# Three-layer edge-message graph network with GRU updates and normalised node outputs

A Trainium2 kernel in raw Bass, and a series of changes to it. Each change is traced through the code, then its result is given.

For each of three layers the kernel walks 208 steps of up to 1024 edges, and a flag loaded at run time chooses a fast or a slow path. On the fast path GPSIMD gathers source rows into `p_src` by indirect DMA, the tensor engine produces edge and node terms in PSUM, and the vector engine adds, clamps and masks them in `both` and folds that into `folds` before `keep` adds the windowed result into `sums`. Nodes are updated in 27 chunks of up to 468, each passing through eight stages, spread over later steps or, for the last chunk, run after the step loop: the gates run on the tensor, scalar and vector engines, and the last layer adds the input rows and normalises. Explicit semaphores such as `joined`, `masked`, `folded`, `kept`, `gru` and `norm` order the engines and the dependent operations within one engine.

## The inputs

The reference program's inputs, by name, type and shape:

~~~text
x: float32 [12500, 64]
src: int32 [212500]
dst: int32 [212500]
edge_attr_16: float32 [212500, 16]
L0_gnn_enc_W: float32 [64, 64]
L0_gnn_enc_b: float32 [64]
L0_gnn_msg_W1: float32 [3, 144, 64]
L0_gnn_msg_b1: float32 [3, 64]
L0_gnn_msg_W2: float32 [3, 64, 64]
L0_gnn_msg_b2: float32 [3, 64]
L0_gnn_gru_Wih: float32 [3, 64, 192]
L0_gnn_gru_Whh: float32 [3, 64, 192]
L0_gnn_gru_bih: float32 [3, 192]
L0_gnn_gru_bhh: float32 [3, 192]
L0_gnn_ro_W1: float32 [64, 64]
L0_gnn_ro_b1: float32 [64]
L0_gnn_ro_W2: float32 [64, 64]
L0_gnn_ro_b2: float32 [64]
~~~

## The kernel

This version passes the check below. Parts that the changes do not touch are left out, as marked.

~~~python
import concourse.bass as bass
from concourse import mybir
from contextlib import ExitStack
F32 = mybir.dt.float32
BF16 = mybir.dt.bfloat16
I32 = mybir.dt.int32
U32 = mybir.dt.uint32
ALU = mybir.AluOpType
ACT = mybir.ActivationFunctionType
AX = mybir.AxisListType
LAYERS = 3
HID = 64
EDGE_DIM = 16
NODES = 12500
EDGES = 212500
EDGE_TILES = 8
STEP = EDGE_TILES * 128
STEPS = -(-EDGES // STEP)
WINDOW = 96
KEDGE = WINDOW + 1 + EDGE_DIM
GROUP = 4
GROUPS = STEPS // GROUP
BLOCKS = 2
RUN = EDGE_TILES // BLOCKS
PAIR = 2 * HID
HOT = WINDOW + 2
LOADS = 16 * (1 + GROUP)
LOOP_STEPS = 8
LOOPS = STEPS // LOOP_STEPS
CHUNK = 468
CPART = CHUNK // 4
CHUNKS = -(-NODES // CHUNK)
LOOPED = CHUNKS - 1
HALF = LOOP_STEPS // 2
NPAD = CHUNKS * CHUNK
NWIN = NPAD + WINDOW
MAX_PASSES = NODES // WINDOW + 1
LAST_NODES = NODES - (CHUNKS - 1) * CHUNK
LAST_PARTS = -(-LAST_NODES // 8) * 2
NLAST = (CHUNKS - 1) * CHUNK + LAST_PARTS * 4
GATHER_SLOTS = LOOP_STEPS
LAST_EDGES = EDGES - (STEPS - 1) * STEP
LAST_TILES = -(-LAST_EDGES // 128)
LAST_ROWS = LAST_EDGES - (LAST_TILES - 1) * 128
assert STEPS == GROUP * GROUPS and LAST_TILES == RUN + 1
SHORT = 16 * (EDGE_TILES - LAST_TILES)
CREDIT = GATHER_SLOTS
ROW_SLOTS = 4
PAIRS = CHUNKS // 2
X_PIECES = [(0, 1), (1, 4), (4, 9), (9, 14)]
ENC_PAIRS = PAIRS + 1
RANGES_AFTER = 10
WEIGHTS = 16
ONES = 6
assert CHUNKS == 2 * PAIRS + 1 and LOOPED == LOOPS
GRU_OPS = 6
NORM_OPS = 9
EPS = 1e-5
def build(nc, io):
    with ExitStack() as ctx:
        def sb(name, shape, dt=F32):
            return ctx.enter_context(nc.sbuf_tensor(name, shape, dt))
        def sem(name):
            return ctx.enter_context(nc.semaphore(name))
        p_tab = [nc.dram_tensor(f"p_tab{l}", [NPAD, HID], F32).ap() for l in range(LAYERS)]
        q_tab = [nc.dram_tensor(f"q_tab{l}", [NWIN, HID], F32).ap() for l in range(LAYERS)]
        rel_tab = nc.dram_tensor("rel_tab", [STEPS // 2, 2 * BLOCKS * 128], F32).ap()
# ... lines 68 to 168 left out
        bank = [ctx.enter_context(nc.psum_tensor(f"bank{i}", [128, 512], F32)) for i in range(5)]
        iota_ps = bank[0][:, 0:WINDOW]
        sum_ps = bank[1]
        zr_ps, n_ps, pq_ps = bank[2], bank[3], bank[4]
        hott_ps = ctx.enter_context(nc.psum_tensor("hott_ps", [128, STEP], BF16))
        pre_ps = [ctx.enter_context(nc.psum_tensor(f"pre_ps{s}", [128, EDGE_TILES, HID], F32)) for s in range(2)]
        edge_ps = [pre_ps[s].rearrange("p g f -> p (g f)") for s in range(2)]
        low_ps, high_ps = (edge_ps[s][:, 0:STEPS] for s in range(2))
        apart_ps = hott_ps[:].bitcast(F32)[:, 0:1]
        node_ps = [bank[0][:, 0:BLOCKS * PAIR], hott_ps[:].bitcast(F32)[:, 0:BLOCKS * PAIR]]
        fold_ps = sum_ps[:, 0:WINDOW]
        spots_ps = sum_ps[:, 256:256 + HOT]
        masks_ps = sum_ps[:, 384:384 + GROUP * 2 * EDGE_TILES]
        count_ps = sum_ps[0:33, 128:128 + WINDOW + 1]
        consts = sem("consts")
        dst_in = sem("dst_in")
        steps_in = sem("steps_in")
        weights_in = sem("weights_in")
        extremes = sem("extremes")
        reduced = sem("reduced")
        ranges_ps = sem("ranges_ps")
        setup = sem("setup")
# ... lines 191 to 209 left out
        hot_t_made = sem("hot_t_made")
        mixed = sem("mixed")
        with_edge = sem("with_edge")
        joined = sem("joined")
        masked = sem("masked")
        folded = sem("folded")
        spread_out = sem("spread_out")
        kept = sem("kept")
        counted = sem("counted")
        in_psum = sem("in_psum")
        masks_in = sem("masks_in")
        enc_in = sem("enc_in")
        x_in = [sem(f"x_in{q}") for q in range(len(X_PIECES))]
        w1_ps = sem("w1_ps")
        w1_sb = sem("w1_sb")
        enc_projected = sem("enc_projected")
        enc_staged = sem("enc_staged")
        stored = [sem(f"stored{s}") for s in range(2)]
        idx_in = [sem(f"idx_in{h}") for h in range(2)]
        edge_in = [sem(f"edge_in{s}") for s in range(2)]
# ... lines 230 to 261 left out
        def done(k):
            return k + (CREDIT + 1)
        def slot_free(k, slots=2):
            return k + (CREDIT + 1 - slots)
        def single_free(k):
            return k + CREDIT
        def arrivals(k, s, each, slots=2):
            return (k - s) * (each // slots) + each
        def cols(c):
            return bass.ds(c * CHUNK, CHUNK)
        def before(l, c):
            return c + l * CHUNKS
        def stored_before(l, c):
            return 32 * (c + CHUNKS * l + ENC_PAIRS // 2)
        def all_stored(eng, l):
            eng.wait_ge(stored[0], 32 * (CHUNKS * l + ENC_PAIRS // 2))
            if l == 0:
                eng.wait_ge(stored[1], 32 * (ENC_PAIRS // 2))
        def enc_rows(table, i):
            rows = table.rearrange("(c p j) f -> p c (j f)", p=CPART, j=4)
            return rows[:, i::ENC_PAIRS]
        def settle(eng):
            eng.sem_inc(pace, 1)
        def load_flags(eng):
            eng.wait_ge(windows, 1)
            return (eng.value_load(flags[0:1, 0:1], min_val=1, max_val=MAX_PASSES),
                    eng.value_load(flags[0:1, 1:2], min_val=0, max_val=STEPS + MAX_PASSES))
        def run_slow(eng, l, passes, lead=None, front=None, back=None, trail=None, chunk_begin=None,
# ... lines 290 to 292 left out
            def part(what, i, k, g, j):
                if what:
                    n = i * LOOP_STEPS + j
                    what(l, n, k + n, (g[0] + n, g[1]), j % GATHER_SLOTS)
            def round_of_steps(i, k, g, first=False, final=False):
                for j in range(LOOP_STEPS):
                    if j + 2 < LOOP_STEPS or not final:
# ... lines 300 to 327 left out
        def chunk_stages(m):
            i, j = m // LOOP_STEPS, m % LOOP_STEPS
            if i == 0:
                return []
            if i < LOOPS - 1:
                return [(i - 1, j)]
            return [(i - 1 + j // HALF, 2 * (j % HALF)), (i - 1 + j // HALF, 2 * (j % HALF) + 1)]
        def last_of(l, c):
            return l * STEPS + (8 * c + 7 if c < LOOPS - 1 else STEPS - HALF - 1 if c == LOOPS - 1 else STEPS - 1)
        def group_bases(eng, kind, g):
            return nc.values_load_multi_w_load_instructions(
                base_i[0:1, GROUP * g:GROUP * (g + 1)], engines=(kind,), min_val=0, max_val=NODES,
                skip_runtime_bounds_check_because="base_i is a destination, at most NODES")[1]
        def parts(c):
            return LAST_PARTS if isinstance(c, int) and c == CHUNKS - 1 else CPART
        def chunk_rows(table, c, n=CPART):
            rows = table.rearrange("(c p j) f -> c p j f", p=CPART, j=4)
            return rows[bass.ds(c, 1), 0:n].rearrange("o p j f -> (o p) j f")
        enc_ps_of = [(sum_ps, zr_ps), (n_ps, pq_ps)]
        def pq_view(ps, n=CPART):
            return ps[0:n, :].rearrange("p (j t f) -> p j t f", j=4, t=2)
        block = ctx.enter_context(nc.Block())
        @block.sync
        def _(sp):
# ... lines 352 to 374 left out
            def lead(l, m, k, g, s):
                if s % HALF == 0:
                    h = s // HALF
                    sp.wait_ge(added, done(k) - (HALF + 1))
                    settle(sp)
                    sp.dma_start(idx[h][:], io["src"][:, bass.ds(m, HALF), :]).then_inc(idx_in[h], 16)
# ... lines 381 to 390 left out
            def end_pass(l, w, k):
                sp.sem_inc(pass_read, 1)
                sp.wait_ge(windows, (passes + 1) * l + w + 2)
                settle(sp)
            def end_passes(l):
                sp.wait_ge(windows, (passes + 1) * (l + 1) + 1)
                settle(sp)
            def chunk_begin(l, c):
                pass
            def chunk_stage(l, j, c, last):
                if l == LAYERS - 1 and j == 2:
                    sp.wait_ge(norm, c * NORM_OPS + 1)
                    settle(sp)
                    sp.dma_start(x_rows[0:parts(c)], chunk_rows(io["x_pad"], c, parts(c))).then_inc(xr_in, 16)
# ... lines 405 to 414 left out
            def group_windows(l, n, g):
                bases = group_bases(sp, mybir.EngineType.SP, g)
                for j in range(GROUP):
                    here = q_tab[l][bass.ds(bases[j], WINDOW), :]
                    pairs = bass.AP(here.tensor, here.offset, [[HID, WINDOW], [1, PAIR]])
                    sp.dma_start(windows_sb[0:WINDOW, GROUP * (n % 2) + j, :], pairs).then_inc(edges_in[n % 2], 16)
            def fast_rows(c):
                if c:
                    sp.wait_ge(norm, (c - 1) * NORM_OPS + 1)
                sp.dma_start(x_rows[0:parts(c)], chunk_rows(io["x_pad"], c, parts(c))).then_inc(xr_in, 16)
            with sp.If(slow == 0):
                for l in range(LAYERS):
# ... lines 427 to 443 left out
        def _(pool):
# ... lines 445 to 460 left out
            pool.dma_start(bias_hzr[:], io["bhh"][0:128, :]).then_inc(weights_in, 16)
            pool.dma_start(bias_in[:], io["bih"][128:192, :]).then_inc(weights_in, 16)
            pool.dma_start(bias_hn[HID:128, :], io["bhh"][128:192, :]).then_inc(weights_in, 16)
            pool.dma_start(ro_w1[HID:128, :], io["ro_W1"]).then_inc(weights_in, 16)
# ... lines 465 to 474 left out
            for n, rows in enumerate(ones):
                if n:
                    pool.wait_ge(cleared, n)
                nc.gpsimd.memset(rows, 1.0).then_inc(cleared, 1)
            nc.gpsimd.memset(state[0:HID, :], 0.0).then_inc(cleared, 1)
            passes, slow = load_flags(pool)
            def lead(l, m, k, g, s):
                h = s // HALF
                if s % HALF == 0:
                    pool.wait_ge(idx_in[h], arrivals(k, s, 16, LOOP_STEPS))
                pool.wait_ge(added, slot_free(k, GATHER_SLOTS))
                settle(pool)
                short = isinstance(m, int) and m == STEPS - 1
# ... lines 488 to 492 left out
            def end_pass(l, w, k):
                pool.wait_ge(added, done(k))
                settle(pool)
                each = 16 * EDGE_TILES * STEPS // GATHER_SLOTS
                pool.inc_swdge_sem(gathered, [each] * (GATHER_SLOTS - 1) + [each - SHORT], mode="sub")
                pool.sem_inc(pass_read, 1)
            with pool.If(slow == 0):
                pool.wait_ge(idx_all_in, 16)
                for l in range(LAYERS):
                    all_stored(pool, l)
                    for m in range(STEPS):
                        k, r = l * STEPS + m, m % ROW_SLOTS
                        if k >= ROW_SLOTS:
                            pool.wait_ge(joined, k - ROW_SLOTS + 1)
                        for t in range(LAST_TILES if m == STEPS - 1 else EDGE_TILES):
                            rows = LAST_ROWS if m == STEPS - 1 and t == LAST_TILES - 1 else 128
                            pool.indirect_dma_start(
                                out=p_src[r][0:rows, t, :], out_offset=None, in_=p_tab[l][0:NODES, :],
                                in_offset=bass.IndirectOffsetOnAxis(ap=idx_all[0:rows, m, t:t + 1], axis=0)).then_inc(gathered[r], 16)
            with pool.Else():
                for l in range(LAYERS):
                    all_stored(pool, l)
                    run_slow(pool, l, passes, lead, end_pass=end_pass)
        @block.tensor
        def _(pe):
# ... lines 518 to 521 left out
            for i in range(ENC_PAIRS):
# ... lines 523 to 531 left out
                if i >= 2:
                    pe.wait_ge(enc_staged, i - 1)
                xv = x_halves[:, cols(i)].rearrange("q (p j) -> q j p", j=4)
                for j in range(4):
# ... lines 536 to 538 left out
                last.then_inc(enc_projected, 1)
            pe.wait_ge(enc_staged, ENC_PAIRS)
            pe.wait_ge(weights_in, 16 * WEIGHTS)
            for l in range(LAYERS):
                if l:
                    pe.wait_ge(vw_sb, l)
                nc.tensor.matmul(zr_ps[:, 0:3 * HID], w2t_b2[:, l, 0:2 * HID], wih[:, l, :], start=True, stop=True)
                nc.tensor.matmul(n_ps[0:HID + 1, 0:3 * HID], w2t_b2[:, l, 2 * HID:], wih[:, l, :], start=True, stop=True).then_inc(vw_ps, 1)
            pe.wait_ge(vw_sb, LAYERS)
            pe.wait_ge(cleared, ONES)
# ... lines 549 to 646 left out
            def fast_chunk(l, c, j):
                n, w, here = before(l, c), 4 * parts(c), slice(c * CHUNK, c * CHUNK + 4 * parts(c))
                if j == 0:
                    if l == 0:
                        nc.tensor.matmul(n_ps[HID:128, 0:w], enc_w[HID:128, :], state[HID:128, here], start=True, stop=True).then_inc(enc_ps, 1)
                        pe.wait_ge(enc_h, c + 1)
                    pe.wait_ge(chunk_in, n + 1)
                    for ps, g in ((zr_ps, 0), (n_ps, 2 * HID)):
                        nc.tensor.matmul(ps[:, 0:w], gate_w[:, l, g:g + 128], state[:, here], start=True, stop=False)
                        end = nc.tensor.matmul(ps[:, 0:w], sum_w[:, l, g:g + 128], chunk_sum[:, 0:w], start=False, stop=True)
                    end.then_inc(gates_ps, 1)
                if j == 3:
                    pe.wait_ge(gru, GRU_OPS * (n + 1))
                    if l < LAYERS - 1:
                        hn = state[:, here].rearrange("q (p j) -> q j p", j=4)
                        for q in range(4):
                            end = nc.tensor.matmul(pq_ps[0:parts(c), q * PAIR:(q + 1) * PAIR], hn[HID:128, q, :],
                                                   w1_nodes[HID:128, l + 1, :], start=True, stop=True)
                        end.then_inc(projected, 1)
                    else:
                        nc.tensor.matmul(zr_ps[0:HID, 0:w], ro_w1[HID:128, :], state[HID:128, here],
                                         start=True, stop=True).then_inc(hid_ps, 1)
                if j == 4 and l == LAYERS - 1:
                    pe.wait_ge(hid_ready, c + 1)
                    hv = hid[:, 0:w].rearrange("q (p j) -> q j p", j=4)
                    for q in range(4):
                        end = nc.tensor.matmul(pq_ps[0:parts(c), q * HID:(q + 1) * HID], hv[:, q, :], ro_w2b[:],
                                               start=True, stop=True)
                    end.then_inc(y_ps, 1)
# ... lines 676 to 702 left out
        def _(act):
# ... lines 704 to 709 left out
            for i in range(ENC_PAIRS):
# ... lines 711 to 713 left out
                for b, ps in enumerate(enc_ps_of[i % 2]):
                    last = nc.scalar.copy(enc_stage[i % 2][:, :, :, 2 * b:2 * b + 2, :].rearrange("p h t j f -> p j h t f"),
                                          ps[0:CPART, :].rearrange("p (j h t f) -> p j h t f", j=2, h=2, t=2))
                last.then_inc(enc_staged, 1)
            act.dma_start(state[HID:128, 0:NPAD], io["x_t"]).then_inc(state_in, 16)
            act.wait_ge(setup, 1)
            for l in range(LAYERS):
                act.wait_ge(vw_ps, l + 1)
                nc.scalar.copy(sum_w[:, l, 0:3 * HID], zr_ps[:, 0:3 * HID])
                nc.scalar.copy(gate_w[WINDOW - HID:HID, l, 0:3 * HID], n_ps[WINDOW - HID:HID, 0:3 * HID])
                nc.scalar.copy(count_w[HID:HID + 1, l, :], n_ps[HID:HID + 1, 0:3 * HID]).then_inc(vw_sb, 1)
            passes, slow = load_flags(act)
            act.wait_ge(cleared, ONES)
            act.wait_ge(bias_ready, 1)
            act.wait_ge(state_in, 16)
            def lead(l, m, k, g, s):
                s = s % 2
                act.wait_ge(flipped, done(k))
                act.wait_ge(combined, slot_free(k))
                nc.scalar.copy(pick[s][0:WINDOW, :], hott_ps[0:WINDOW, :]).then_inc(pick_ready, 1)
            def back(l, m, k, g, s):
                s = s % 2
                act.wait_ge(added, done(k))
                act.wait_ge(scattered, slot_free(k))
                nc.scalar.activation(msg[s][:, :, 0:HID], pre[s][:], ACT.Relu).then_inc(msg_ready, 1)
            def chunk_begin(l, c):
                n, w = before(l, c), 4 * parts(c)
                act.wait_ge(gru, n * GRU_OPS + 1)
                if l:
                    act.wait_ge(h_kept, CHUNKS * l + 1)
                settle(act)
                nc.scalar.copy(chunk[HID:128, 0:w], state[HID:128, bass.ds(c * CHUNK, w)]).then_inc(chunk_h_in, 1)
            def chunk_stage(l, j, c, last):
                n, w = before(l, c), 4 * parts(c)
# ... lines 748 to 751 left out
                if j == 1:
                    act.wait_ge(gates_ps, n + 1)
                    nc.scalar.activation(zr[:, 0:w], zr_ps[:, 0:w], ACT.Sigmoid, bias=bias_zr[:, l:l + 1]).then_inc(zr_ready, 1)
                if j == 2:
                    act.wait_ge(gru, GRU_OPS * n + 4)
                    nc.scalar.activation(n_hi[HID:128, 0:w], npre[:, 0:w], ACT.Tanh, bias=bias_in[:, l:l + 1]).then_inc(n_ready, 1)
                if j == 3 and l < LAYERS - 1:
                    act.wait_ge(gru, GRU_OPS * (n + 1) + 1)
                    settle(act)
                    nc.scalar.copy(state[HID:128, bass.ds(c * CHUNK, w)], h_next[HID:128, 0:w]).then_inc(h_kept, 1)
                if j == 4 and l < LAYERS - 1:
                    act.wait_ge(projected, n + 2)
                    act.wait_ge(stored[0], stored_before(l, c))
                    nc.scalar.copy(stage[0:parts(c)].rearrange("p t j f -> p j t f"), pq_view(pq_ps, parts(c))).then_inc(staged, 1)
                    act.wait_ge(staged, n + 2)
                    act.dma_start(chunk_rows(p_tab[l + 1], c, parts(c)), stage[0:parts(c), 0]).then_inc(stored[0], 16)
                    act.dma_start(chunk_rows(q_tab[l + 1][0:NPAD, :], c, parts(c)), stage[0:parts(c), 1]).then_inc(stored[0], 16)
                if j == 4 and l == LAYERS - 1:
                    act.wait_ge(hid_ps, c + 2)
                    act.wait_ge(norm, c * NORM_OPS + 1)
                    nc.scalar.activation(hid[0:HID, 0:w], zr_ps[0:HID, 0:w], ACT.Relu, bias=ro_b1[:]).then_inc(hid_ready, 1)
                if j == 6 and l == LAYERS - 1:
                    act.wait_ge(norm, c * NORM_OPS + 8)
# ... lines 775 to 784 left out
            def fast_chunk(l, c, j):
                n, w, at = before(l, c), 4 * parts(c), c * CHUNK
                if j == 0:
                    act.wait_ge(kept, last_of(l, c) + 1)
                    nc.scalar.copy(chunk_sum[0:HID, 0:w], sums[0:HID, at + 1:at + 1 + w])
                    nc.scalar.copy(chunk_sum[HID:128, 0:w], sums[HID:128, at:at + w]).then_inc(chunk_in, 1)
                if j == 1:
                    act.wait_ge(gates_ps, n + 1)
                    nc.scalar.activation(zr[:, 0:w], zr_ps[:, 0:w], ACT.Sigmoid, bias=bias_zr[:, l:l + 1]).then_inc(zr_ready, 1)
                if j == 2:
                    act.wait_ge(gru, GRU_OPS * n + 3)
                    nc.scalar.activation(n_ps[HID:128, 0:w], npre[:, 0:w], ACT.Tanh, bias=bias_in[:, l:l + 1]).then_inc(n_ready, 1)
                if j == 4 and l < LAYERS - 1:
                    act.wait_ge(projected, n + 1)
                    act.wait_ge(stored[0], stored_before(l, c))
                    nc.scalar.copy(stage[0:parts(c)].rearrange("p t j f -> p j t f"), pq_view(pq_ps, parts(c))).then_inc(staged, 1)
                    act.wait_ge(staged, n + 1)
                    act.dma_start(chunk_rows(p_tab[l + 1], c, parts(c)), stage[0:parts(c), 0]).then_inc(stored[0], 16)
                    act.dma_start(chunk_rows(q_tab[l + 1][0:NPAD, :], c, parts(c)), stage[0:parts(c), 1]).then_inc(stored[0], 16)
                if j == 4 and l == LAYERS - 1:
                    act.wait_ge(hid_ps, c + 1)
                    nc.scalar.activation(hid[0:HID, 0:w], zr_ps[0:HID, 0:w], ACT.Relu, bias=ro_b1[:]).then_inc(hid_ready, 1)
                if j == 6 and l == LAYERS - 1:
                    act.wait_ge(norm, c * NORM_OPS + 7)
                    nc.scalar.activation(sd[0:parts(c)], veps[0:parts(c)], ACT.Sqrt).then_inc(sd_ready, 1)
                if j == 7 and l == LAYERS - 1:
                    act.wait_ge(norm, (c + 1) * NORM_OPS)
                    if c == CHUNKS - 1:
                        whole = LAST_NODES // 64 * 16
                        rows = io["out"][c * CHUNK:NODES, :].rearrange("(p j) f -> p j f", j=4)
                        act.dma_start(rows[0:whole], y_out[0:whole]).then_inc(out_done, 16)
                        act.dma_start(rows[whole:], y_out[whole:LAST_NODES // 4]).then_inc(out_done, 16)
                    else:
                        act.dma_start(chunk_rows(io["out"][0:(CHUNKS - 1) * CHUNK, :], c), y_out[:]).then_inc(out_done, 16)
            with act.If(slow == 0):
                act.wait_ge(enc_bias, 2)
                for l in range(LAYERS):
                    if l:
                        act.wait_ge(mixed, l * STEPS)
                    row = source[WINDOW:WINDOW + 1, l].rearrange("o t f -> o (t f)").unsqueeze(1)
                    nc.scalar.copy(windows_sb[WINDOW:WINDOW + 1], row.to_broadcast([1, 2 * GROUP, PAIR])).then_inc(bias_rows, 1)
                    for m in range(STEPS):
                        for c, j in chunk_stages(m):
# ... lines 828 to 843 left out
        def _(dve):
# ... lines 845 to 850 left out
            nc.vector.memset(units, 1.0)
            nc.vector.memset(sums[:, ENC_PAIRS * CHUNK:], 0.0).then_inc(sums_clear, 1)
            dve.wait_ge(consts, 2)
            dve.wait_ge(steps_in, 16)
            nc.vector.tensor_reduce(low_high[:, 0, :], dst_steps, AX.X, ALU.min)
            nc.vector.tensor_reduce(low_high[:, 1, :], dst_steps, AX.X, ALU.max).then_inc(extremes, 1)
            dve.wait_ge(extremes, 1)
            steps_on = ident[0:STEPS // 2, 0:STEPS // 2].unsqueeze(2).to_broadcast([STEPS // 2, STEPS // 2, 2])
# ... lines 859 to 864 left out
            nc.vector.tensor_tensor(masks[:, :, 1, :], runs, runs[:, :, 0:1].to_broadcast([128, STEPS * BLOCKS, RUN]),
                                    ALU.subtract).then_inc(prepared, 1)
            dve.wait_ge(first_in, 16)
            nc.vector.tensor_tensor(first_rel.rearrange("p (j e) -> p j e", j=2), first_i.rearrange("p (j e) -> p j e", j=2),
                                    low_high[:, 0, :].unsqueeze(2).to_broadcast([STEPS // 2, 2, BLOCKS * 128]), ALU.subtract).then_inc(first_done, 1)
            dve.wait_ge(prepared, 1)
            whole = masks[:, 0:STEPS * BLOCKS - 1, 1, :]
            nc.vector.tensor_reduce(far[:], whole, AX.XY, ALU.max)
            nc.vector.tensor_reduce(near[:], whole, AX.XY, ALU.min).then_inc(prepared, 1)
            dve.wait_ge(prepared, 2)
            nc.vector.tensor_scalar(apart[:], far[:], 1.0, None, ALU.is_gt)
# ... lines 876 to 879 left out
            def link(op):
                chain[0] += 1
                op.then_inc(setup, 1)
                dve.wait_ge(setup, chain[0])
# ... lines 884 to 917 left out
            def rel_of(m):
                return rel[:, bass.ds(m, 1), :].rearrange("p o g -> p (o g)").unsqueeze(2).to_broadcast([128, EDGE_TILES, WINDOW])
            node = iota_ps.unsqueeze(1).to_broadcast([128, EDGE_TILES, WINDOW])
            def lead(l, m, k, g, s):
                s = s % 2
                dve.wait_ge(flipped, slot_free(k))
                nc.vector.tensor_tensor(hot_t[s][:], rel_of(m), node, ALU.is_equal).then_inc(hot_t_ready, 1)
            def front(l, m, k, g, s):
                s = s % 2
                dve.wait_ge(scattered, slot_free(k))
                nc.vector.tensor_tensor(hot[s][:], rel_of(m), node, ALU.is_equal).then_inc(hot_ready, 1)
# ... lines 929 to 954 left out
            def end_passes(l):
                nc.vector.tensor_tensor(rel[:], dst_i[:], base_all[:].unsqueeze(2).to_broadcast([128, STEPS, EDGE_TILES]), ALU.subtract)
                nc.vector.tensor_copy(start_f[:], base_f).then_inc(window_step, 1)
                nc.vector.tensor_scalar(base_i[:], base_f, float(NODES), None, ALU.min).then_inc(windows, 1)
                dve.wait_ge(windows, (passes + 1) * (l + 1) + 1)
                settle(dve)
            def chunk_begin(l, c):
                w = 4 * parts(c)
                if l == 0:
                    dve.wait_ge(enc_ps, c + 1)
                    nc.vector.tensor_scalar(chunk[HID:128, 0:w], n_ps[HID:128, 0:w], enc_b[HID:128, :], None,
                                            ALU.add).then_inc(enc_h, 1)
            def chunk_stage(l, j, c, last):
                n, w = before(l, c), 4 * parts(c)
                g0 = GRU_OPS * n + 1
                if j == 1:
                    dve.wait_ge(chunk_in, n + 1)
                    dve.wait_ge(summed, done(last))
                    nc.vector.tensor_copy(sums[0:HID + 1, bass.ds(c * CHUNK, w)], zeros[0:HID + 1, 0:w]).then_inc(gru, 1)
                    dve.wait_ge(zr_ready, n + 1)
                    nc.vector.scalar_tensor_tensor(rn[:, 0:w], n_ps[HID:128, 0:w], bias_hn[HID:128, l:l + 1], zr[HID:128, 0:w],
                                                   ALU.add, ALU.mult).then_inc(gru, 1)
                    dve.wait_ge(gru, g0 + 2)
                    nc.vector.tensor_tensor(npre[:, 0:w], n_ps[0:HID, 0:w], rn[:, 0:w], ALU.add).then_inc(gru, 1)
                if j == 2:
                    dve.wait_ge(n_ready, n + 1)
                    nc.vector.tensor_tensor(diff[:, 0:w], chunk[HID:128, 0:w], n_hi[HID:128, 0:w], ALU.subtract).then_inc(gru, 1)
                    dve.wait_ge(gru, g0 + 4)
                    nc.vector.tensor_tensor(zdiff[HID:128, 0:w], zr[0:HID, 0:w], diff[:, 0:w], ALU.mult).then_inc(gru, 1)
                    dve.wait_ge(gru, g0 + 5)
                    if l < LAYERS - 1:
                        dve.wait_ge(projected, n + 1)
                        dve.wait_ge(h_kept, n + 1)
                    else:
                        dve.wait_ge(hid_ps, c + 1)
                    nc.vector.tensor_tensor(h_next[HID:128, 0:w], n_hi[HID:128, 0:w], zdiff[HID:128, 0:w], ALU.add).then_inc(gru, 1)
                if j == 5 and l == LAYERS - 1:
                    n0, p = c * NORM_OPS + 1, parts(c)
                    dve.wait_ge(y_ps, c + 1)
                    dve.wait_ge(xr_in, c * 16 + 16)
                    nc.vector.tensor_tensor(y[0:p], pq_ps[0:p, 0:4 * HID].rearrange("p (j f) -> p j f", j=4), x_rows[0:p], ALU.add).then_inc(norm, 1)
                    dve.wait_ge(norm, n0 + 1)
                    nc.vector.tensor_reduce(ysum[0:p], y[0:p], AX.X, ALU.add).then_inc(norm, 1)
                    dve.wait_ge(norm, n0 + 2)
                    nc.vector.tensor_scalar(ymean[0:p], ysum[0:p], 1.0 / HID, None, ALU.mult).then_inc(norm, 1)
                    dve.wait_ge(norm, n0 + 3)
                    nc.vector.tensor_tensor(yc[0:p], y[0:p], ymean[0:p].unsqueeze(2).to_broadcast([p, 4, HID]), ALU.subtract).then_inc(norm, 1)
                    dve.wait_ge(norm, n0 + 4)
                    nc.vector.tensor_tensor(ysq[0:p], yc[0:p], yc[0:p], ALU.mult).then_inc(norm, 1)
                    dve.wait_ge(norm, n0 + 5)
                    nc.vector.tensor_reduce(vsum[0:p], ysq[0:p], AX.X, ALU.add).then_inc(norm, 1)
                    dve.wait_ge(norm, n0 + 6)
                    nc.vector.tensor_scalar(veps[0:p], vsum[0:p], 1.0 / HID, EPS, ALU.mult, ALU.add).then_inc(norm, 1)
                if j == 6 and l == LAYERS - 1:
                    n0, p = c * NORM_OPS + 1, parts(c)
                    dve.wait_ge(sd_ready, c + 1)
                    nc.vector.reciprocal(rstd[0:p], sd[0:p]).then_inc(norm, 1)
                    dve.wait_ge(norm, n0 + 8)
                    dve.wait_ge(out_done, c * 16 + 16)
                    nc.vector.tensor_tensor(y_out[0:p], yc[0:p], rstd[0:p].unsqueeze(2).to_broadcast([p, 4, HID]), ALU.mult).then_inc(norm, 1)
            def make_hot(n):
                g = n % GROUPS
                first = rel_first[:, GROUP * g:GROUP * (g + 1), :].rearrange("p s b -> p (s b)").unsqueeze(2).to_broadcast([128, GROUP * BLOCKS, HOT])
                nc.vector.tensor_tensor(hot_all[n % 2][:], first, spots_ps.unsqueeze(1).to_broadcast([128, GROUP * BLOCKS, HOT]), ALU.is_equal)
                if n < GROUPS:
                    runs = masks[:, GROUP * BLOCKS * g:GROUP * BLOCKS * (g + 1)].rearrange("p b j g -> p (b j) g")
                    nc.vector.tensor_reduce(run_counts[:], runs, AX.X, ALU.add).then_inc(counted, 1)
                    dve.wait_ge(counted, n + 1)
                    nc.vector.tensor_copy(counts[n % 2][:, :, 32], run_counts[:])
            def make_hot_t(n):
                rows = hot_rows[n % 2][0:WINDOW, :]
                dve.wait_ge(rows_in[n % 2], 16 * (n // 2 + 1))
                nc.vector.tensor_scalar(rows, rows, row_f[0:WINDOW, 0:1], None, ALU.is_equal).then_inc(hot_t_made, 1)
            def landed(k):
                m, l = k % STEPS, k // STEPS
                full = l * (STEPS // ROW_SLOTS) + m // ROW_SLOTS + 1
                short = l + (m == STEPS - 1) if m % ROW_SLOTS == (STEPS - 1) % ROW_SLOTS else 0
                return 16 * (EDGE_TILES * full - (EDGE_TILES - LAST_TILES) * short)
            def edge_sums(k):
                m, r = k % STEPS, k % ROW_SLOTS
                rows = p_src[r].rearrange("p t f -> p (t f)")
                dve.wait_ge(gathered[r], landed(k))
                dve.wait_ge(mixed, k + 1)
                nc.vector.tensor_tensor(rows, edge_ps[k % 2], rows, ALU.add).then_inc(with_edge, 1)
                five = [128, BLOCKS, 2, RUN, HID]
                dve.wait_ge(with_edge, k + 1)
                nc.vector.tensor_tensor(
                    both.rearrange("p (f b j g) -> p b j g f", b=BLOCKS, j=2, g=RUN),
                    rows.rearrange("p (b g f) -> p b g f", b=BLOCKS, g=RUN).unsqueeze(2).to_broadcast(five),
                    node_ps[k % 2].rearrange("p (b j f) -> p b j f", b=BLOCKS, j=2).unsqueeze(3).to_broadcast(five), ALU.add).then_inc(joined, 1)
            def drop_masked(k):
                m = k % STEPS
                dve.wait_ge(joined, k + 1)
                if k % GROUP == 0:
                    group_masks = masks[:, BLOCKS * m:BLOCKS * (m + GROUP)].rearrange("p b j g -> p (b j g)")
                    nc.vector.tensor_copy(masks_ps, group_masks).then_inc(masks_in, 1)
                    dve.wait_ge(masks_in, k // GROUP + 1)
                runs = both.rearrange("p (f e) -> p f e", f=HID)
                edge_masks = masks_ps[:, k % GROUP * 2 * EDGE_TILES:(k % GROUP + 1) * 2 * EDGE_TILES].unsqueeze(1).to_broadcast([128, HID, 2 * EDGE_TILES])
                nc.vector.scalar_tensor_tensor(runs, runs, 0.0, edge_masks, ALU.max, ALU.mult).then_inc(masked, 1)
            def fold(k):
                dve.wait_ge(masked, k + 1)
                nc.vector.tensor_reduce(folds[:].rearrange("p b (j f) -> p (b j) f", j=2), both.rearrange("p (f e g) -> p e f g", g=RUN, f=HID),
                                        AX.X, ALU.add).then_inc(folded, 1)
            def keep(k, base):
                dve.wait_ge(spread_out, k + 1)
                if k < STEPS:
                    here = bass.ds(base, WINDOW + 1)
                    nc.vector.tensor_tensor(state[32:33, here], count_ps[32:33, :], state[32:33, here], ALU.add)
                here = bass.ds(base + 1, WINDOW)
                nc.vector.tensor_tensor(sums[:, here], fold_ps, sums[:, here], ALU.add).then_inc(kept, 1)
            def fast_chunk(l, c, j):
                n, w, here = before(l, c), 4 * parts(c), slice(c * CHUNK, c * CHUNK + 4 * parts(c))
                g0 = GRU_OPS * n
                if j == 0 and l == 0:
                    dve.wait_ge(enc_ps, c + 1)
                    nc.vector.tensor_scalar(state[HID:128, here], n_ps[HID:128, 0:w], enc_b[HID:128, :], None,
                                            ALU.add).then_inc(enc_h, 1)
                if j == 1:
                    dve.wait_ge(chunk_in, n + 1)
                    nc.vector.memset(sums[:, c * CHUNK:c * CHUNK + (w if c < CHUNKS - 1 else w + 4)], 0.0).then_inc(gru, 1)
                    dve.wait_ge(zr_ready, n + 1)
                    nc.vector.scalar_tensor_tensor(rn[:, 0:w], n_ps[HID:128, 0:w], bias_hn[HID:128, l:l + 1], zr[HID:128, 0:w],
                                                   ALU.add, ALU.mult).then_inc(gru, 1)
                    dve.wait_ge(gru, g0 + 2)
                    nc.vector.tensor_tensor(npre[:, 0:w], n_ps[0:HID, 0:w], rn[:, 0:w], ALU.add).then_inc(gru, 1)
                if j == 2:
                    dve.wait_ge(n_ready, n + 1)
                    nc.vector.tensor_tensor(n_ps[0:HID, 0:w], state[HID:128, here], n_ps[HID:128, 0:w], ALU.subtract).then_inc(gru, 1)
                    dve.wait_ge(gru, g0 + 4)
                    nc.vector.tensor_tensor(zdiff[HID:128, 0:w], zr[0:HID, 0:w], n_ps[0:HID, 0:w], ALU.mult).then_inc(gru, 1)
                    dve.wait_ge(gru, g0 + 5)
                    nc.vector.tensor_tensor(state[HID:128, here], n_ps[HID:128, 0:w], zdiff[HID:128, 0:w], ALU.add).then_inc(gru, 1)
                if j == 5 and l == LAYERS - 1:
                    n0, p = c * NORM_OPS, parts(c)
                    dve.wait_ge(y_ps, c + 1)
                    dve.wait_ge(xr_in, c * 16 + 16)
                    ys = pq_ps[0:p, 0:4 * HID].rearrange("p (j f) -> p j f", j=4)
                    nc.vector.tensor_tensor(ys, ys, x_rows[0:p], ALU.add).then_inc(norm, 1)
                    dve.wait_ge(norm, n0 + 1)
                    nc.vector.tensor_reduce(ysum[0:p], ys, AX.X, ALU.add).then_inc(norm, 1)
                    dve.wait_ge(norm, n0 + 2)
                    nc.vector.tensor_scalar(ymean[0:p], ysum[0:p], 1.0 / HID, None, ALU.mult).then_inc(norm, 1)
                    dve.wait_ge(norm, n0 + 3)
                    nc.vector.tensor_tensor(yc[0:p], ys, ymean[0:p].unsqueeze(2).to_broadcast([p, 4, HID]), ALU.subtract).then_inc(norm, 1)
                    dve.wait_ge(norm, n0 + 4)
                    nc.vector.tensor_tensor(ysq[0:p], yc[0:p], yc[0:p], ALU.mult).then_inc(norm, 1)
                    dve.wait_ge(norm, n0 + 5)
                    nc.vector.tensor_reduce(vsum[0:p], ysq[0:p], AX.X, ALU.add).then_inc(norm, 1)
                    dve.wait_ge(norm, n0 + 6)
                    nc.vector.tensor_scalar(veps[0:p], vsum[0:p], 1.0 / HID, EPS, ALU.mult, ALU.add).then_inc(norm, 1)
                if j == 6 and l == LAYERS - 1:
                    n0, p = c * NORM_OPS, parts(c)
                    dve.wait_ge(sd_ready, c + 1)
                    nc.vector.reciprocal(rstd[0:p], sd[0:p]).then_inc(norm, 1)
                    dve.wait_ge(norm, n0 + 8)
                    if c:
                        dve.wait_ge(out_done, c * 16)
                    nc.vector.tensor_tensor(y_out[0:p], yc[0:p], rstd[0:p].unsqueeze(2).to_broadcast([p, 4, HID]), ALU.mult).then_inc(norm, 1)
            with dve.If(slow == 0):
                last_masks = masks[:, STEPS * BLOCKS - 1]
                dve.wait_ge(enc_staged, ENC_PAIRS)
                nc.vector.tensor_copy(spots_ps, iota_i[:]).then_inc(in_psum, 1)
                dve.wait_ge(prepared, 4)
                nc.vector.memset(last_masks[:, 0, 1:], 0.0)
                nc.vector.memset(last_masks[:, 1, :], 0.0)
                nc.vector.memset(counts_all[:], 0.0)
                nc.vector.tensor_tensor(rel_first[:], dst_i[:].rearrange("p s (b g) -> p s b g", g=RUN)[:, :, :, 0],
                                        base_all[:].unsqueeze(2).to_broadcast([128, STEPS, BLOCKS]), ALU.subtract).then_inc(prepared, 1)
                dve.wait_ge(prepared, 5)
                dve.wait_ge(in_psum, 1)
                make_hot(0)
                make_hot_t(0)
                dve.wait_ge(cleared, ONES)
                for l in range(LAYERS):
                    bases = None
                    for m in range(STEPS):
                        k = l * STEPS + m
                        edge_sums(k)
                        if m:
                            keep(k - 1, bases[(m - 1) % GROUP])
                        drop_masked(k)
                        if m % GROUP == 1 and k // GROUP + 1 < LAYERS * GROUPS:
                            make_hot(k // GROUP + 1)
                        if m % GROUP == 2 and k // GROUP + 1 < LAYERS * GROUPS:
                            make_hot_t(k // GROUP + 1)
                        fold(k)
                        if m % GROUP == 0:
                            bases = group_bases(dve, mybir.EngineType.DVE, m // GROUP)
                        for c, j in chunk_stages(m):
                            fast_chunk(l, c, j)
                    keep(l * STEPS + STEPS - 1, bases[GROUP - 1])
                    for j in range(LOOP_STEPS):
                        fast_chunk(l, LOOPED, j)
            with dve.Else():
                for credit in (hot_t_ready, hot_ready, added, summed):
                    dve.sem_inc(credit, CREDIT)
                dve.sem_inc(gru, 1)
                dve.sem_inc(norm, 1)
                dve.wait_ge(prepared, 4)
                nc.vector.tensor_tensor(rel[:], dst_i[:], base_all[:].unsqueeze(2).to_broadcast([128, STEPS, EDGE_TILES]), ALU.subtract).then_inc(prepared, 1)
                dve.wait_ge(prepared, 5)
                for l in range(LAYERS):
                    if l:
                        dve.wait_ge(gru, GRU_OPS * CHUNKS * l + 1)
                    run_slow(dve, l, passes, lead, front, back, trail, chunk_begin, chunk_stage, end_pass, end_passes)
def kernel(**inputs):
# ... lines 1162 to 1166 left out
    def pad(v, n, fill=0):
        out = np.full((n,) + v.shape[1:], fill, v.dtype)
        out[:len(v)] = v
        return out
# ... lines 1171 to 1176 left out
    def gates(v):
        return v.reshape(v.shape[:-1] + (3, HID))[..., [1, 0, 2], :].reshape(v.shape)
# ... lines 1179 to 1213 left out
    for name, v in arrays.items():
# ... lines 1215 to 1218 left out
        io[name] = nc.dram_tensor(f"in_{name}", v.shape, dt, kind="ExternalInput").ap()
    io["out"] = nc.dram_tensor("out", (NODES, HID), F32, kind="ExternalOutput").ap()
# ... lines 1221 to 1224 left out
~~~

## The check

Each version is built for the chip and then run in the instruction-level simulator with its race detector on. The run must end, and the outputs must be finite and agree with the reference within bounds. A version can fail by a data race (a PSUM bank conflict among them), a semaphore race, a deadlock, NaN or inf, wrong values, a read of memory that it has not written, or a refusal by the build. The simulator fills memory that was never written with NaN and refuses most reads of bytes that still belong to an earlier tile.

## Change 1, to the kernel above

This one passes the check and is taken as given; a later change starts from it.

~~~diff
--- before.py
+++ after.py
@@ -177,8 +177,6 @@
         apart_ps = hott_ps[:].bitcast(F32)[:, 0:1]
         node_ps = [bank[0][:, 0:BLOCKS * PAIR], hott_ps[:].bitcast(F32)[:, 0:BLOCKS * PAIR]]
         fold_ps = sum_ps[:, 0:WINDOW]
-        spots_ps = sum_ps[:, 256:256 + HOT]
-        masks_ps = sum_ps[:, 384:384 + GROUP * 2 * EDGE_TILES]
         count_ps = sum_ps[0:33, 128:128 + WINDOW + 1]
         consts = sem("consts")
         dst_in = sem("dst_in")
@@ -216,8 +214,6 @@
         spread_out = sem("spread_out")
         kept = sem("kept")
         counted = sem("counted")
-        in_psum = sem("in_psum")
-        masks_in = sem("masks_in")
         enc_in = sem("enc_in")
         x_in = [sem(f"x_in{q}") for q in range(len(X_PIECES))]
         w1_ps = sem("w1_ps")
@@ -793,7 +789,7 @@
                     nc.scalar.activation(zr[:, 0:w], zr_ps[:, 0:w], ACT.Sigmoid, bias=bias_zr[:, l:l + 1]).then_inc(zr_ready, 1)
                 if j == 2:
                     act.wait_ge(gru, GRU_OPS * n + 3)
-                    nc.scalar.activation(n_ps[HID:128, 0:w], npre[:, 0:w], ACT.Tanh, bias=bias_in[:, l:l + 1]).then_inc(n_ready, 1)
+                    nc.scalar.activation(n_hi[HID:128, 0:w], npre[:, 0:w], ACT.Tanh, bias=bias_in[:, l:l + 1]).then_inc(n_ready, 1)
                 if j == 4 and l < LAYERS - 1:
                     act.wait_ge(projected, n + 1)
                     act.wait_ge(stored[0], stored_before(l, c))
@@ -1015,7 +1011,7 @@
             def make_hot(n):
                 g = n % GROUPS
                 first = rel_first[:, GROUP * g:GROUP * (g + 1), :].rearrange("p s b -> p (s b)").unsqueeze(2).to_broadcast([128, GROUP * BLOCKS, HOT])
-                nc.vector.tensor_tensor(hot_all[n % 2][:], first, spots_ps.unsqueeze(1).to_broadcast([128, GROUP * BLOCKS, HOT]), ALU.is_equal)
+                nc.vector.tensor_tensor(hot_all[n % 2][:], first, iota_f[:].unsqueeze(1).to_broadcast([128, GROUP * BLOCKS, HOT]), ALU.is_equal)
                 if n < GROUPS:
                     runs = masks[:, GROUP * BLOCKS * g:GROUP * BLOCKS * (g + 1)].rearrange("p b j g -> p (b j) g")
                     nc.vector.tensor_reduce(run_counts[:], runs, AX.X, ALU.add).then_inc(counted, 1)
@@ -1042,15 +1038,9 @@
                     both.rearrange("p (f b j g) -> p b j g f", b=BLOCKS, j=2, g=RUN),
                     rows.rearrange("p (b g f) -> p b g f", b=BLOCKS, g=RUN).unsqueeze(2).to_broadcast(five),
                     node_ps[k % 2].rearrange("p (b j f) -> p b j f", b=BLOCKS, j=2).unsqueeze(3).to_broadcast(five), ALU.add).then_inc(joined, 1)
-            def drop_masked(k):
-                m = k % STEPS
                 dve.wait_ge(joined, k + 1)
-                if k % GROUP == 0:
-                    group_masks = masks[:, BLOCKS * m:BLOCKS * (m + GROUP)].rearrange("p b j g -> p (b j g)")
-                    nc.vector.tensor_copy(masks_ps, group_masks).then_inc(masks_in, 1)
-                    dve.wait_ge(masks_in, k // GROUP + 1)
                 runs = both.rearrange("p (f e) -> p f e", f=HID)
-                edge_masks = masks_ps[:, k % GROUP * 2 * EDGE_TILES:(k % GROUP + 1) * 2 * EDGE_TILES].unsqueeze(1).to_broadcast([128, HID, 2 * EDGE_TILES])
+                edge_masks = masks[:, BLOCKS * m:BLOCKS * (m + 1)].rearrange("p b j g -> p (b j g)").unsqueeze(1).to_broadcast([128, HID, 2 * EDGE_TILES])
                 nc.vector.scalar_tensor_tensor(runs, runs, 0.0, edge_masks, ALU.max, ALU.mult).then_inc(masked, 1)
             def fold(k):
                 dve.wait_ge(masked, k + 1)
@@ -1080,11 +1070,11 @@
                     nc.vector.tensor_tensor(npre[:, 0:w], n_ps[0:HID, 0:w], rn[:, 0:w], ALU.add).then_inc(gru, 1)
                 if j == 2:
                     dve.wait_ge(n_ready, n + 1)
-                    nc.vector.tensor_tensor(n_ps[0:HID, 0:w], state[HID:128, here], n_ps[HID:128, 0:w], ALU.subtract).then_inc(gru, 1)
+                    nc.vector.tensor_tensor(diff[:, 0:w], state[HID:128, here], n_hi[HID:128, 0:w], ALU.subtract).then_inc(gru, 1)
                     dve.wait_ge(gru, g0 + 4)
-                    nc.vector.tensor_tensor(zdiff[HID:128, 0:w], zr[0:HID, 0:w], n_ps[0:HID, 0:w], ALU.mult).then_inc(gru, 1)
+                    nc.vector.tensor_tensor(zdiff[HID:128, 0:w], zr[0:HID, 0:w], diff[:, 0:w], ALU.mult).then_inc(gru, 1)
                     dve.wait_ge(gru, g0 + 5)
-                    nc.vector.tensor_tensor(state[HID:128, here], n_ps[HID:128, 0:w], zdiff[HID:128, 0:w], ALU.add).then_inc(gru, 1)
+                    nc.vector.tensor_tensor(state[HID:128, here], n_hi[HID:128, 0:w], zdiff[HID:128, 0:w], ALU.add).then_inc(gru, 1)
                 if j == 5 and l == LAYERS - 1:
                     n0, p = c * NORM_OPS, parts(c)
                     dve.wait_ge(y_ps, c + 1)
@@ -1113,8 +1103,6 @@
                     nc.vector.tensor_tensor(y_out[0:p], yc[0:p], rstd[0:p].unsqueeze(2).to_broadcast([p, 4, HID]), ALU.mult).then_inc(norm, 1)
             with dve.If(slow == 0):
                 last_masks = masks[:, STEPS * BLOCKS - 1]
-                dve.wait_ge(enc_staged, ENC_PAIRS)
-                nc.vector.tensor_copy(spots_ps, iota_i[:]).then_inc(in_psum, 1)
                 dve.wait_ge(prepared, 4)
                 nc.vector.memset(last_masks[:, 0, 1:], 0.0)
                 nc.vector.memset(last_masks[:, 1, :], 0.0)
@@ -1122,7 +1110,6 @@
                 nc.vector.tensor_tensor(rel_first[:], dst_i[:].rearrange("p s (b g) -> p s b g", g=RUN)[:, :, :, 0],
                                         base_all[:].unsqueeze(2).to_broadcast([128, STEPS, BLOCKS]), ALU.subtract).then_inc(prepared, 1)
                 dve.wait_ge(prepared, 5)
-                dve.wait_ge(in_psum, 1)
                 make_hot(0)
                 make_hot_t(0)
                 dve.wait_ge(cleared, ONES)
@@ -1133,14 +1120,13 @@
                         edge_sums(k)
                         if m:
                             keep(k - 1, bases[(m - 1) % GROUP])
-                        drop_masked(k)
+                        fold(k)
+                        if m % GROUP == 0:
+                            bases = group_bases(dve, mybir.EngineType.DVE, m // GROUP)
                         if m % GROUP == 1 and k // GROUP + 1 < LAYERS * GROUPS:
                             make_hot(k // GROUP + 1)
                         if m % GROUP == 2 and k // GROUP + 1 < LAYERS * GROUPS:
                             make_hot_t(k // GROUP + 1)
-                        fold(k)
-                        if m % GROUP == 0:
-                            bases = group_bases(dve, mybir.EngineType.DVE, m // GROUP)
                         for c, j in chunk_stages(m):
                             fast_chunk(l, c, j)
                     keep(l * STEPS + STEPS - 1, bases[GROUP - 1])
~~~

## Change 2, on top of change 1

This one passes the check and is taken as given; a later change starts from it.

~~~diff
--- before.py
+++ after.py
@@ -45,7 +45,6 @@
 assert STEPS == GROUP * GROUPS and LAST_TILES == RUN + 1
 SHORT = 16 * (EDGE_TILES - LAST_TILES)
 CREDIT = GATHER_SLOTS
-ROW_SLOTS = 4
 PAIRS = CHUNKS // 2
 X_PIECES = [(0, 1), (1, 4), (4, 9), (9, 14)]
 ENC_PAIRS = PAIRS + 1
@@ -497,9 +496,9 @@
                 for l in range(LAYERS):
                     all_stored(pool, l)
                     for m in range(STEPS):
-                        k, r = l * STEPS + m, m % ROW_SLOTS
-                        if k >= ROW_SLOTS:
-                            pool.wait_ge(joined, k - ROW_SLOTS + 1)
+                        k, r = l * STEPS + m, m % GATHER_SLOTS
+                        if k >= GATHER_SLOTS:
+                            pool.wait_ge(joined, k - GATHER_SLOTS + 1)
                         for t in range(LAST_TILES if m == STEPS - 1 else EDGE_TILES):
                             rows = LAST_ROWS if m == STEPS - 1 and t == LAST_TILES - 1 else 128
                             pool.indirect_dma_start(
@@ -1023,11 +1022,11 @@
                 nc.vector.tensor_scalar(rows, rows, row_f[0:WINDOW, 0:1], None, ALU.is_equal).then_inc(hot_t_made, 1)
             def landed(k):
                 m, l = k % STEPS, k // STEPS
-                full = l * (STEPS // ROW_SLOTS) + m // ROW_SLOTS + 1
-                short = l + (m == STEPS - 1) if m % ROW_SLOTS == (STEPS - 1) % ROW_SLOTS else 0
+                full = l * (STEPS // GATHER_SLOTS) + m // GATHER_SLOTS + 1
+                short = l + (m == STEPS - 1) if m % GATHER_SLOTS == (STEPS - 1) % GATHER_SLOTS else 0
                 return 16 * (EDGE_TILES * full - (EDGE_TILES - LAST_TILES) * short)
             def edge_sums(k):
-                m, r = k % STEPS, k % ROW_SLOTS
+                m, r = k % STEPS, k % GATHER_SLOTS
                 rows = p_src[r].rearrange("p t f -> p (t f)")
                 dve.wait_ge(gathered[r], landed(k))
                 dve.wait_ge(mixed, k + 1)
@@ -1035,16 +1034,16 @@
                 five = [128, BLOCKS, 2, RUN, HID]
                 dve.wait_ge(with_edge, k + 1)
                 nc.vector.tensor_tensor(
-                    both.rearrange("p (f b j g) -> p b j g f", b=BLOCKS, j=2, g=RUN),
+                    both.rearrange("p (b j g f) -> p b j g f", b=BLOCKS, j=2, g=RUN),
                     rows.rearrange("p (b g f) -> p b g f", b=BLOCKS, g=RUN).unsqueeze(2).to_broadcast(five),
                     node_ps[k % 2].rearrange("p (b j f) -> p b j f", b=BLOCKS, j=2).unsqueeze(3).to_broadcast(five), ALU.add).then_inc(joined, 1)
                 dve.wait_ge(joined, k + 1)
-                runs = both.rearrange("p (f e) -> p f e", f=HID)
-                edge_masks = masks[:, BLOCKS * m:BLOCKS * (m + 1)].rearrange("p b j g -> p (b j g)").unsqueeze(1).to_broadcast([128, HID, 2 * EDGE_TILES])
+                runs = both.rearrange("p (e f) -> p e f", f=HID)
+                edge_masks = masks[:, BLOCKS * m:BLOCKS * (m + 1)].rearrange("p b j g -> p (b j g)").unsqueeze(2).to_broadcast([128, 2 * EDGE_TILES, HID])
                 nc.vector.scalar_tensor_tensor(runs, runs, 0.0, edge_masks, ALU.max, ALU.mult).then_inc(masked, 1)
             def fold(k):
                 dve.wait_ge(masked, k + 1)
-                nc.vector.tensor_reduce(folds[:].rearrange("p b (j f) -> p (b j) f", j=2), both.rearrange("p (f e g) -> p e f g", g=RUN, f=HID),
+                nc.vector.tensor_reduce(folds[:].rearrange("p b (j f) -> p (b j) f", j=2), both.rearrange("p (e g f) -> p e f g", g=RUN, f=HID),
                                         AX.X, ALU.add).then_inc(folded, 1)
             def keep(k, base):
                 dve.wait_ge(spread_out, k + 1)
@@ -1079,14 +1078,13 @@
                     n0, p = c * NORM_OPS, parts(c)
                     dve.wait_ge(y_ps, c + 1)
                     dve.wait_ge(xr_in, c * 16 + 16)
-                    ys = pq_ps[0:p, 0:4 * HID].rearrange("p (j f) -> p j f", j=4)
-                    nc.vector.tensor_tensor(ys, ys, x_rows[0:p], ALU.add).then_inc(norm, 1)
+                    nc.vector.tensor_tensor(y[0:p], pq_ps[0:p, 0:4 * HID].rearrange("p (j f) -> p j f", j=4), x_rows[0:p], ALU.add).then_inc(norm, 1)
                     dve.wait_ge(norm, n0 + 1)
-                    nc.vector.tensor_reduce(ysum[0:p], ys, AX.X, ALU.add).then_inc(norm, 1)
+                    nc.vector.tensor_reduce(ysum[0:p], y[0:p], AX.X, ALU.add).then_inc(norm, 1)
                     dve.wait_ge(norm, n0 + 2)
                     nc.vector.tensor_scalar(ymean[0:p], ysum[0:p], 1.0 / HID, None, ALU.mult).then_inc(norm, 1)
                     dve.wait_ge(norm, n0 + 3)
-                    nc.vector.tensor_tensor(yc[0:p], ys, ymean[0:p].unsqueeze(2).to_broadcast([p, 4, HID]), ALU.subtract).then_inc(norm, 1)
+                    nc.vector.tensor_tensor(yc[0:p], y[0:p], ymean[0:p].unsqueeze(2).to_broadcast([p, 4, HID]), ALU.subtract).then_inc(norm, 1)
                     dve.wait_ge(norm, n0 + 4)
                     nc.vector.tensor_tensor(ysq[0:p], yc[0:p], yc[0:p], ALU.mult).then_inc(norm, 1)
                     dve.wait_ge(norm, n0 + 5)
~~~

## Change 3, to the kernel above

~~~diff
--- before.py
+++ after.py
@@ -1122,7 +1122,6 @@
                 nc.vector.tensor_tensor(rel_first[:], dst_i[:].rearrange("p s (b g) -> p s b g", g=RUN)[:, :, :, 0],
                                         base_all[:].unsqueeze(2).to_broadcast([128, STEPS, BLOCKS]), ALU.subtract).then_inc(prepared, 1)
                 dve.wait_ge(prepared, 5)
-                dve.wait_ge(in_psum, 1)
                 make_hot(0)
                 make_hot_t(0)
                 dve.wait_ge(cleared, ONES)
~~~

The vector engine's wait on `in_psum` before `make_hot(0)` is removed, while the copy into `spots_ps` still increments that semaphore. Two things are to be checked: whether the wait for `prepared` at 5 also guarantees that the earlier write of `spots_ps` has completed before `make_hot` reads it, and whether the tensor engine's first use of `sum_ps` in the step loop stays ordered after that write.

On the vector queue, `nc.vector.tensor_copy(spots_ps, iota_i[:]).then_inc(in_psum, 1)` is followed by three memsets and then by the `tensor_tensor` into `rel_first`, which takes `prepared` from 4 to 5. The Trainium skill, in "VectorE: DVE Perf Modes", says that a semaphore or one intervening Vector op removes the stale read after a write on this engine. Here four ops intervene, and `dve.wait_ge(prepared, 5)` holds the queue until the last of them has finished. The copy is therefore complete and `in_psum` stands at 1 before `make_hot(0)` reads `spots_ps`. The deleted wait was already satisfied whenever the queue reached it.

`spots_ps` is columns 256 to 353 of `sum_ps`. The encoder's use of that bank is closed by `dve.wait_ge(enc_staged, ENC_PAIRS)` before the copy. The step loop's other views are `fold_ps` at columns 0 to 95, `count_ps` at 128 to 224 and `masks_ps`, which the vector engine writes, at 384 to 447. No tensor-engine wait changes, and vector increments such as `counted`, `hot_t_made` and `folded` still come from ops queued behind the finished copy. The tensor engine keeps the same order after the write.

Verdict: it passes the check.

Result: the version passed the check.

## Change 4, on top of change 2

~~~diff
--- before.py
+++ after.py
@@ -1078,13 +1078,14 @@
                     n0, p = c * NORM_OPS, parts(c)
                     dve.wait_ge(y_ps, c + 1)
                     dve.wait_ge(xr_in, c * 16 + 16)
-                    nc.vector.tensor_tensor(y[0:p], pq_ps[0:p, 0:4 * HID].rearrange("p (j f) -> p j f", j=4), x_rows[0:p], ALU.add).then_inc(norm, 1)
+                    ys = pq_ps[0:p, 0:4 * HID].rearrange("p (j f) -> p j f", j=4)
+                    nc.vector.tensor_tensor(ys, ys, x_rows[0:p], ALU.add).then_inc(norm, 1)
                     dve.wait_ge(norm, n0 + 1)
-                    nc.vector.tensor_reduce(ysum[0:p], y[0:p], AX.X, ALU.add).then_inc(norm, 1)
+                    nc.vector.tensor_reduce(ysum[0:p], ys, AX.X, ALU.add).then_inc(norm, 1)
                     dve.wait_ge(norm, n0 + 2)
                     nc.vector.tensor_scalar(ymean[0:p], ysum[0:p], 1.0 / HID, None, ALU.mult).then_inc(norm, 1)
                     dve.wait_ge(norm, n0 + 3)
-                    nc.vector.tensor_tensor(yc[0:p], y[0:p], ymean[0:p].unsqueeze(2).to_broadcast([p, 4, HID]), ALU.subtract).then_inc(norm, 1)
+                    nc.vector.tensor_tensor(yc[0:p], ys, ymean[0:p].unsqueeze(2).to_broadcast([p, 4, HID]), ALU.subtract).then_inc(norm, 1)
                     dve.wait_ge(norm, n0 + 4)
                     nc.vector.tensor_tensor(ysq[0:p], yc[0:p], yc[0:p], ALU.mult).then_inc(norm, 1)
                     dve.wait_ge(norm, n0 + 5)
~~~

The fast path's normalisation sum returns from `y` to an in-place update of `pq_ps`, from which `ysum` and `yc` are then computed. Two things are to be checked: whether the tensor engine's next write to `pq_ps` comes only after the read that makes `yc`, and whether the in-place sum through `ys` has landed, by the `norm` waits, before each later read.

In the last layer the tensor engine writes `pq_ps` in `fast_chunk` stage 4, after `pe.wait_ge(hid_ready, c + 1)`. That count needs the scalar engine's `hid`, which needs `hid_ps` from stage 3, which sits behind `pe.wait_ge(gru, GRU_OPS * (n + 1))`. The vector engine makes six `gru` increments per chunk in stages 1 and 2, and `chunk_stages`, with the loop for `LOOPED` after the steps, gives it all eight stages of one chunk before the next begins. In stage 5 it also stops at `dve.wait_ge(norm, n0 + 4)`, which the op making `yc` satisfies. The next chunk's `gru` increments therefore follow the finished read of `ys`, and the next `pq_ps` matmuls follow those increments.

The in-place add raises `norm` to `n0 + 1`, and the queue waits for that count before the reduction into `ysum`. The read for `yc` stands behind `n0 + 3`, so both readers find the sum landed. The add takes one PSUM input, since `x_rows` is filled by DMA, and writes fp32 words over the elements it read. Nine `norm` increments per chunk remain, so the other counts keep their meaning.

Verdict: it passes the check.

Result: the version passed the check.

## Change 5, to the kernel above

~~~diff
--- before.py
+++ after.py
@@ -1133,14 +1133,13 @@
                         edge_sums(k)
                         if m:
                             keep(k - 1, bases[(m - 1) % GROUP])
-                        drop_masked(k)
+                        fold(k)
+                        if m % GROUP == 0:
+                            bases = group_bases(dve, mybir.EngineType.DVE, m // GROUP)
                         if m % GROUP == 1 and k // GROUP + 1 < LAYERS * GROUPS:
                             make_hot(k // GROUP + 1)
                         if m % GROUP == 2 and k // GROUP + 1 < LAYERS * GROUPS:
                             make_hot_t(k // GROUP + 1)
-                        fold(k)
-                        if m % GROUP == 0:
-                            bases = group_bases(dve, mybir.EngineType.DVE, m // GROUP)
                         for c, j in chunk_stages(m):
                             fast_chunk(l, c, j)
                     keep(l * STEPS + STEPS - 1, bases[GROUP - 1])
~~~

In the fast step loop the call to `drop_masked(k)` is taken out, and `fold(k)` and the load of `bases` move ahead of `make_hot` and `make_hot_t`. Two things are to be checked: whether `masked` still reaches the count `k + 1` that `fold` waits for, and whether `both` holds values already clamped at zero and multiplied by the edge masks when `fold` reduces it.

`fold(k)` opens with `dve.wait_ge(masked, k + 1)`. The increment for that count is `.then_inc(masked, 1)` on the `scalar_tensor_tensor` inside `drop_masked`, and the fast loop no longer calls that function. At `k` = 0, `edge_sums(0)` raises `joined` to 1 and `keep` is skipped because `m` is 0. The queue then meets `fold(0)`, which asks for `masked` at 1 while it is 0.

The vector engine stops there, so the `tensor_reduce` that would raise `folded` never runs and `folded` stays at 0. `keep(0, ...)` lies further down the same queue, so `kept` stays at 0, while the scalar engine's stage 0 of chunk 0 asks for `last_of(0, 0) + 1`, which is 8. GPSIMD passes its wait at `k` = 4 with `joined` at 1 and blocks at `k` = 5, which needs 2. The engine they all wait on is itself waiting for an op it was never given.

`both` is a second fault: it would hold the joined sums neither clamped at zero nor multiplied by the masks. The wait stands before the reduction in `fold`, so the deadlock comes first.

Verdict: it deadlocks.

Result: the version deadlocked.

~~~text
DeadlockException: Deadlock detected!
simulate(): machine quiescent with 46 timeline(s) still parked — deadlock:
  core 0 I-213: parked on SemWait { wait: SyncWait { sync_type: semaphore, id: 130, ant_name: Some("mixed"), wait_mode: sem_ge_imm, wait_value: Some(4), wait_reg: None }, receive_overhead_ns: 0 }
  core 0 I-25114: parked on DeviceAcquire { device: Engine { engine: PE, component: WAIT_STAGE }, role: OTHER, parts: DeviceParts { mask: 65535, mode: 0 } }
  core 0 I-25114: parked on SemWait { wait: SyncWait { sync_type: semaphore, id: 134, ant_name: Some("folded"), wait_mode: sem_ge_imm, wait_value: Some(1), wait_reg: None }, receive_overhead_ns: 29 }
  core 0 I-25115: parked on DeviceAcquire { device: Engine { engine: PE, component: WAIT_STAGE }, role: OTHER, parts: DeviceParts { mask: 65535, mode: 0 } }
[cut]
~~~
